# A change to a kernel

A Trainium2 kernel in raw Bass for eight cores. Each change is traced through the code before it is run; then its result is given, and at the end why.

## The inputs

From the reference program:

~~~python
kernel_name = 'mk_seq_postln_d1_jaxref_4096_dffe32'
def setup_inputs(seed: int = 0):
    np.random.seed(seed)
    _w = jnp.asarray
    def _L0_attn_setup():
        import jax, jax.numpy as jnp
        import numpy as np
        EMB_DIM = 4096
        N_HEADS = 32
        QKV_DIM = EMB_DIM // N_HEADS
        B, S = (4, 4096)
        key = jax.random.key(seed)
        ks = jax.random.split(key, 7)
        std = 1.0 / np.sqrt(EMB_DIM)
        x = jax.random.normal(ks[0], (B, S, EMB_DIM), dtype=jnp.float32)
        Wq = jax.random.normal(ks[1], (EMB_DIM, QKV_DIM, N_HEADS), dtype=jnp.float32) * std
        bq = jnp.zeros((QKV_DIM, N_HEADS), dtype=jnp.float32)
        Wk = jax.random.normal(ks[2], (EMB_DIM, QKV_DIM, 1), dtype=jnp.float32) * std
        bk = jnp.zeros((QKV_DIM, 1), dtype=jnp.float32)
        Wv = jax.random.normal(ks[3], (EMB_DIM, QKV_DIM, 1), dtype=jnp.float32) * std
        bv = jnp.zeros((QKV_DIM, 1), dtype=jnp.float32)
        return {'x': x, 'Wq': Wq, 'bq': bq, 'Wk': Wk, 'bk': bk, 'Wv': Wv, 'bv': bv}
    _L0_attn_in = _L0_attn_setup()
    def _L0_ffn_setup():
        import jax, jax.numpy as jnp
        import numpy as np
        SCALING = 32.0 / 16.0
        key = jax.random.key(seed)
        ks = jax.random.split(key, 7)
        B, T, D, O, R, E = (4, 2048, 4096, 4096, 16, 8)
        x = jax.random.normal(ks[0], (B, T, D), dtype=jnp.float32)
        base_W = jax.random.normal(ks[1], (O, D), dtype=jnp.float32) * D ** (-0.5)
        base_b = jax.random.normal(ks[2], (O,), dtype=jnp.float32) * 0.01
        router_W = jax.random.normal(ks[3], (2 * E - 1, D), dtype=jnp.float32) * D ** (-0.5)
        router_b = jax.random.normal(ks[4], (2 * E - 1,), dtype=jnp.float32) * 0.01
        A = jax.random.normal(ks[5], (E, R, D), dtype=jnp.float32) * D ** (-0.5)
        Bm = jax.random.normal(ks[6], (E, O, R), dtype=jnp.float32) * R ** (-0.5)
        assigned_idx = 0
        others = [i for i in range(E) if i != assigned_idx]
        expert_map = jnp.array([assigned_idx] * E + others, dtype=jnp.int32)
        return {'x': x, 'base_W': base_W, 'base_b': base_b, 'router_W': router_W, 'router_b': router_b, 'A': A, 'B': Bm, 'expert_map': expert_map}
    _L0_ffn_in = _L0_ffn_setup()
    _d = {
        "L0_attn_x": _L0_attn_in["x"],
        "L0_attn_Wq": _L0_attn_in["Wq"],
        "L0_attn_bq": _L0_attn_in["bq"],
        "L0_attn_Wk": _L0_attn_in["Wk"],
        "L0_attn_bk": _L0_attn_in["bk"],
        "L0_attn_Wv": _L0_attn_in["Wv"],
        "L0_attn_bv": _L0_attn_in["bv"],
        "L0_ffn_base_W": _L0_ffn_in["base_W"],
        "L0_ffn_base_b": _L0_ffn_in["base_b"],
        "L0_ffn_router_W": _L0_ffn_in["router_W"],
        "L0_ffn_router_b": _L0_ffn_in["router_b"],
        "L0_ffn_A": _L0_ffn_in["A"],
        "L0_ffn_B": _L0_ffn_in["B"],
        "L0_ffn_expert_map": _L0_ffn_in["expert_map"],
    }
    _x0 = _d["L0_attn_x"]
    _d["L0_attn_x"] = jax.random.normal(jax.random.fold_in(jax.random.key(seed), 1), (2, 8192, 4096), dtype=_x0.dtype)
    del _x0
    return _d
~~~

## The kernel

This version passes the check below. Parts that the changes do not touch are left out, as marked.

~~~python
from contextlib import ExitStack
import numpy as np
import ml_dtypes
import concourse.bass as bass
import concourse.mybir as mybir
from concourse.bass_utils import run_bass_kernel_spmd
F32 = mybir.dt.float32
BF16 = mybir.dt.bfloat16
I32 = mybir.dt.int32
AF = mybir.ActivationFunctionType
ALU = mybir.AluOpType
AX = mybir.AxisListType
NT = 2048
T = 16
NCH = 32
D = 4096
NHS = 16
HW = 256
SCALE_Q = 1.0 / float(np.sqrt(128.0))
EPS = 1e-5
NQP = 64
QC = 129
KO = NCH * QC
AHEAD = 7
SUMMED = 11
NSTEP = 8 * T
ZCOLS = 13 * HW
NJ = 6
def bf(a):
    return np.ascontiguousarray(a).astype(ml_dtypes.bfloat16)
class Sem:
    def __init__(self, nc, st, name):
        self.h = st.enter_context(nc.semaphore(name))
        self.n = 0
    def inc(self, instr, amount=1):
        instr.then_inc(self.h, amount)
        self.n += amount
        return self.n
class Ring:
    def __init__(self, nc, st, name, r):
        self.s = [Sem(nc, st, f"{name}{i}") for i in range(r)]
        self.r = r
        self.i = 0
    def issue(self, eng, out, in_):
        self.s[self.i % self.r].inc(eng.dma_start(out, in_), 16)
        self.i += 1
    def landed(self, eng, i):
        eng.wait_ge(self.s[i % self.r].h, 16 * (i // self.r + 1))
def ahead_order():
    order = [(0, 0), (0, 1), (1, 0), (1, 1)]
    for t in range(2, 12):
        order += [(0, t), (1, t)]
    assert len(order) == 24
    order += [(0, t) for t in range(12, 16)]
    order += [(1, t) for t in range(12, 16)]
    for h in range(2, AHEAD):
        order += [(h, t) for t in range(T)]
    return order
STEP_MMS = (15, 19, 18, 20, 17, 19, 20, 20)
def gemm_mms(n):
    more = 9 if n == 0 else -9 if n == NSTEP - 1 else 0
    return STEP_MMS[n % 8] + more
def beside_order():
    starts = [0]
    for n in range(NSTEP):
        starts.append(starts[-1] + gemm_mms(n))
    total = starts[-1] // NCH
    def at(mms):
        n = next((x for x in range(NSTEP) if starts[x + 1] > mms), NSTEP - 1)
        return n + (mms - starts[n]) / gemm_mms(n)
    left = {h: list(range(T)) for h in range(AHEAD, 12)}
    order = []
    h = AHEAD
    for j in range(total):
        s0, s1 = at(j * NCH), at((j + 1) * NCH)
        raw = [t for t in left[h] if s1 <= 8 * (t + 1) + 1 and h < SUMMED]
        has = [t for t in left[h] if s0 >= 8 * (t + 1) + 6]
        t = max(raw) if raw else min(has)
        left[h].remove(t)
        order.append((h, t, not raw))
        if not left[h]:
            h += 1
    assert h == 11, h
    return order, left[11]
BESIDE, REST = beside_order()
JOBS = [("z", h, t, False) for h, t in ahead_order()]
NA = len(JOBS)
JOBS += [("z", h, t, o) for h, t, o in BESIDE]
NB = len(JOBS)
AFTER = [("z", 11, t, True) for t in REST[:4]]
AFTER += [("ar", None, 0, True), ("z", 11, REST[4], True), ("ar", None, 1, True),
          ("z", 11, REST[5], True), ("ar", None, 2, True), ("ar", None, 3, True)]
assert len(REST) == 6
for _t in range(T):
    AFTER.append(("d", 12, _t, True))
    if _t + 4 < T:
        AFTER.append(("ar", None, _t + 4, True))
JOBS += AFTER
NJOB = len(JOBS)
RAW = {(h, t): not o for kind, h, t, o in JOBS if kind == "z"}
FIRST, FINAL = {}, {}
RAWEND = {}
STORE = {}
BY_ACT, BY_DVE, BY_AR = {}, {}, {}
for _k, (_kind, _h, _t, _o) in enumerate(JOBS):
    if _h is not None:
        FIRST.setdefault(_h, _k)
        FINAL[_h] = _k
        STORE[_k] = len(STORE)
    if _kind == "z":
        BY_ACT[_k] = len(BY_ACT)
        if not _o:
            RAWEND[_t] = _k
    elif _kind == "d":
        BY_DVE[_k] = len(BY_DVE)
    else:
        BY_AR[_k] = len(BY_AR)
NSTORE = len(STORE)
LAST_AR = max(BY_AR)
FIRST_U = tuple(range(24, 32)) + tuple(range(24))
SLOT = {h: h % 2 for h in range(14)}
SLOT[14], SLOT[15] = 2, 0
TURN = {}
for _h in range(NHS):
    TURN[_h] = sum(1 for g in range(_h) if SLOT[g] == SLOT[_h])
START = np.concatenate([[0], np.cumsum([gemm_mms(n) for n in range(NSTEP)])]).tolist()
def done_step(k):
    e = (k - NA + 1) * NCH
    return next(n for n in range(NSTEP) if START[n + 1] >= e)
W_BEFORE = {2: 2, 3: 8, 4: 20, 5: 33, 6: 46}
V_AFTER = {7: 0, 15: 1, 28: 2, 31: 3}
NZA = 8
W_TILE = {h: (done_step(FINAL[h - 2]) + 2) // 8 + 1 for h in (9, 10, 11, 12)}
assert max(W_TILE.values()) < T, W_TILE
SUM_AT = {9: W_TILE[9] + 1, 10: W_TILE[10] + 1}
Y8_FROM = 6
def row_home(t):
    if t < 6:
        return t
    return t - 6 if t < 12 else t - 4
SLOTS_U = (4, 9, 14, 19, 24, 29)
SLOTS_V = (10, 21)
PER = [0, 0, 7, 7, 7] + [8] * 9 + [3, 0]
assert sum(PER) == NJ * T
ROWS_AFTER = {0: [3], 1: [4], 2: [5], 3: [6, 7], 4: [8], 5: [9], 6: [10], 7: [11], 8: [12],
              9: [13], 10: [14], 11: [15]}
def build_program():
    nc = bass.Bass("TRN2", target_bir_lowering=False, dynamic_dma_scratch_size=4096)
    def dram(name, shape, dt=F32, kind="ExternalInput"):
        return nc.dram_tensor(name, shape, dt, kind=kind).ap()
# ... lines 151 to 163 left out
    y_d = dram("y", [NT, D], F32, "ExternalOutput")
    z_d = dram("z", [NT, ZCOLS], BF16, "Internal")
    qd_d = dram("qd", [2, 128 * 2048], BF16, "Internal")
    p = np.arange(128)
# ... lines 168 to 175 left out
    iota_h = nc.inline_tensor(bf(np.tile(io.reshape(1, 120), (128, 1))), "c_iota")
    st = ExitStack()
    with st:
        st.enter_context(nc.allow_low_precision(reason="sums in float32, rounded once as stored"))
        mk = lambda name: Sem(nc, st, name)
        base0 = ((nc.sbuf_base + 31) // 32) * 32
        top = nc.sbuf_usable_end
        mem = {}
        def place(at, *what):
            for name, n, dt in what:
                sz = n * (2 if dt is BF16 else 4)
                mem[name] = nc.alloc_sbuf_tensor_at(name, [128, n], dt, offset=at)
                at += (sz + 31) // 32 * 32
            assert at <= top, (what[-1][0], at, top)
            return at
        at = place(base0, ("xT", T * D, BF16))
        wat = at
        at = place(at, ("w0", NCH * HW, BF16), ("w1", NCH * HW, BF16))
        at = place(at, ("wr", SUMMED * HW, BF16), ("std", T, F32), ("ep2", T, F32),
                   ("p2", 2048, BF16))
        place(at - 4096, ("bqs", 32, F32))
        place(at - 4096, ("bn2", T * 54, F32), ("mv2", 2 * T, F32), ("ln2", T, F32),
              ("rs2", T, F32), ("nmn", T, F32), ("nm2", T, F32))
        regQ = at
        at = place(regQ, ("qk", T * 256, BF16))
        place(regQ, *[(f"wqs{i}", 2048, BF16) for i in range(4)])
        regT = at
        at = place(regT + 8192, ("wqk", NCH * 258, BF16), ("wv", NCH * 128, BF16),
                   ("biasqk", 256, F32))
        regV = at
        at = place(regV, ("vT", NT, BF16))
        place(at, *[(f"za{i}", HW, BF16) for i in range(NZA)])
        at = place(at, *[(f"zo{i}", HW, BF16) for i in range(4)])
        b1 = place(regT, ("qe0", 2048, BF16), ("qe1", 2048, BF16), ("p0", 2048, BF16),
                   ("p1", 2048, BF16), ("p3", 2048, BF16), ("vm0", 512, BF16),
                   ("vm1", 512, BF16), ("e0", 128, F32), ("ou0", 128, F32),
                   ("ql", 128, BF16), ("qh", 128, BF16))
        wvat = regT + 8192 + NCH * 258 * 2
        assert b1 <= wvat
        b1 = place(wvat, *[(f"km{i}{x}", 128, BF16) for i in range(2) for x in range(2)],
                   ("qm0", 128, BF16), ("qm1", 128, BF16), ("nm", 128, BF16),
                   ("nmsw", 128, BF16), ("tq0", 128, BF16), ("tq1", 128, BF16))
        after_attention = b1
        place(b1, ("t1q", 128, F32))
        b1 = place(b1, ("e1", 128, F32), ("ou1", 128, F32), ("rc", 64, F32))
        place(b1, ("x4", 512, F32))
        b1 = place(b1, ("sq", 2048, BF16))
        assert b1 <= wvat + NCH * 128 * 2
        b1 = place(b1, ("oneh", 128, BF16), ("ouh", 128, BF16), ("oneb", 128, BF16),
                   ("sx0", 128, BF16), ("sx1", 128, BF16))
        assert b1 <= regV, (b1, regV)
        place(at, ("sr0", 512, BF16), ("sr1", 256, BF16), ("var1", T, F32), ("lnv", T, F32),
              ("rst", T, F32))
        place(at + 2048, ("idm", 128, BF16), ("idf", 128, F32),
              ("sel", 6, F32), ("sxn", T, F32), ("epsc", 1, F32), ("bvc", 1, F32),
              ("bqc", 1, F32), ("kmx", 1, F32), ("kmn", 1, F32))
        c1 = place(regT, ("btb", D, BF16), ("bb8", D, BF16))
        regC = c1
        c1 = place(regC, ("arw", NCH * 143, BF16))
        c1 = place(c1, ("ars0", 143, F32), ("ars1", 143, F32), ("ars2", 143, F32))
        assert c1 <= after_attention, (c1, after_attention)
        c2 = place(regV, ("rbb", 15, F32), ("iota", 120, BF16), ("emi", 15, I32), ("emf", 15, F32),
                   ("oh", 120, F32),
                   ("lg0", 15, F32), ("lg1", 15, F32), ("nmx0", 1, F32), ("nmx1", 1, F32),
                   ("er0", 15, F32), ("er1", 15, F32), ("sme0", 1, F32), ("sme1", 1, F32),
                   ("rcp", 1, F32), ("m8", 8, F32), ("rest", 15, F32), ("ps", 15, F32),
                   ("w8x", 120, F32), ("w8", 8, F32), ("hb0", 128, BF16), ("hb1", 128, BF16))
        assert c2 <= regV + 2 * NT, (c2, regV)
        place(regC, ("w2", NCH * HW, BF16))
        f1 = regC + NCH * HW * 2
        place(f1, ("tm0", 512, F32), ("tm1", 512, F32), *[(f"yo{i}", 512, F32) for i in range(3)])
        w2at = regC
        w12n = (w2at - (wat + NCH * HW * 2)) // 2 + NCH * HW
# ... lines 249 to 254 left out
        pS = [st.enter_context(nc.psum_tensor(f"pS{i}", [128, 1024], F32)).ap() for i in range(2)]
        pN = st.enter_context(nc.psum_tensor("pN", [128, 512], F32)).ap()
        pM = st.enter_context(nc.psum_tensor("pM", [128, 512], F32)).ap()
        pF = [st.enter_context(nc.psum_tensor(f"pF{i}", [128, 512], F32)).ap() for i in range(2)]
# ... lines 259 to 261 left out
        W = [m[f"w{i}"].rearrange("p (c n) -> p c n", c=NCH) for i in range(3)]
        wqk_n = NCH * 258
        def wqk(c):
            return bass.AP(mem["wqk"], c * QC, [[wqk_n, 128], [KO + c * 128 - c * QC, 2], [1, QC]])
# ... lines 266 to 270 left out
        QE = [m["qe0"], m["qe1"]]
        PB = [m["p0"], m["p1"], m["p2"], m["p3"]]
        KM = [[m["km00"], m["km01"]], [m["km10"], m["km11"]]]
        QM = [m["qm0"], m["qm1"]]
        low_, high_ = m["sel"][:, 0:1], m["sel"][:, 1:2]
        m4_ = [m["sel"][:, 2 + j:3 + j] for j in range(4)]
        def oT(t):
            return qk[:, t, 0:128]
        def hwT(t):
            return qk[:, t, 128:256]
        def slab(h, lo, hi):
            if h in (13, 14):
                return bass.AP(w12h, (h - 13) * (w12n - NCH * HW) + lo * HW,
                               [[w12n, 128], [HW, hi - lo], [1, HW]])
            return W[SLOT[h]][:, lo:hi, :]
        def w12(c):
            return bass.AP(w12h, c * HW, [[w12n, 128], [w12n - NCH * HW, 2], [1, HW]])
        s_id = mk("s_id"); s_idm = mk("s_idm"); s_bq = mk("s_bq"); s_bqr = mk("s_bqr"); s_bqp = mk("s_bqp")
        s_bqk = mk("s_bqk"); s_bv = mk("s_bv"); s_kv = mk("s_kv"); s_wv = mk("s_wv"); s_one = mk("s_one")
        s_x = [mk(f"s_x{t}") for t in range(T)]
        s_x0 = [mk(f"s_x0_{j}") for j in range(2)]
        s_w = [[mk(f"s_w{i}_{j}") for j in range(4)] for i in range(3)]
        r_wq = Ring(nc, st, "s_wq", 4)
        s_wqr = mk("s_wqr")
        s_wr = mk("s_wr")
        s_eye = mk("s_eye")
        s_g = mk("s_g"); s_ge = mk("s_ge"); s_gd = mk("s_gd"); s_ga = mk("s_ga")
        s_bd = mk("s_bd")
        r_z = Ring(nc, st, "s_z", 4)
        r_za = Ring(nc, st, "s_za", NZA)
        s_q = mk("s_q"); s_qe = mk("s_qe"); s_vq = mk("s_vq"); s_ve = mk("s_ve")
        s_qz = mk("s_qz"); s_pz = mk("s_pz"); s_zd = mk("s_zd")
        s_km = mk("s_km"); s_vm = mk("s_vm"); s_qx = [mk(f"s_qx{i}") for i in range(2)]; s_s = mk("s_s")
        s_ex = mk("s_ex"); s_nd = mk("s_nd"); s_xt = mk("s_xt"); s_tr = mk("s_tr")
        s_xp = mk("s_xp"); s_sh = mk("s_sh"); s_qm = mk("s_qm")
        s_pp = mk("s_pp"); s_oh = mk("s_oh"); s_qd = [mk(f"s_qd{i}") for i in range(2)]
        s_dv = mk("s_dv"); s_mn = mk("s_mn"); s_sx = mk("s_sx"); s_ot = mk("s_ot"); s_fold = mk("s_fold")
        s_sq = mk("s_sq"); s_vr = mk("s_vr"); s_vs = mk("s_vs"); s_lnv = mk("s_lnv")
        s_std = mk("s_std"); s_v = mk("s_v")
        s_ar = mk("s_ar"); s_bt = mk("s_bt"); s_c3 = mk("s_c3"); s_b8 = mk("s_b8")
        s_nmx = mk("s_nmx"); s_er = mk("s_er"); s_hw = mk("s_hw"); s_ht = mk("s_ht")
        s_hte = mk("s_hte")
        s_u = mk("s_u"); s_vv = mk("s_vv"); s_ue = mk("s_ue"); s_vve = mk("s_vve")
        s_c = mk("s_c"); s_ct = mk("s_ct"); s_ca = mk("s_ca")
        s_row = [[mk(f"s_row{t}_{i}") for i in range(2)] for t in range(6)]
        s_mv = mk("s_mv"); s_l2 = mk("s_l2"); s_r2 = mk("s_r2"); s_n2 = mk("s_n2")
        s_y = mk("s_y"); s_yv = mk("s_yv"); r_y = Ring(nc, st, "s_yd", 3); r_y8 = Ring(nc, st, "s_y8", 8)
        def w_landed(eng, h, j):
            eng.wait_ge(s_w[SLOT[h]][j].h, 16 * (TURN[h] + 1))
        def evicted(eng, k):
            if k in BY_ACT:
                eng.wait_ge(s_ge.h, BY_ACT[k] + 1)
            elif k in BY_DVE:
                eng.wait_ge(s_gd.h, BY_DVE[k] + 1)
            else:
                eng.wait_ge(s_ga.h, BY_AR[k] + 1)
        def corr_jobs(t):
            return range(sum(PER[:t]), sum(PER[:t + 1]))
        with nc.Block() as blk:
            @blk.gpsimd
            def _(g):
                def load_w(h):
                    s = SLOT[h]
                    if h >= 2:
                        before = [x for x in range(h) if SLOT[x] == s][-1]
                        g.wait_ge(s_g.h, FINAL[before] + 1)
                        if before < SUMMED:
                            g.wait_ge(s_wr.h, 8 * (before + 1))
                    for j in range(4):
                        load_quarter(h, j)
                def load_quarter(h, j):
                    s_w[SLOT[h]][j].inc(g.dma_start(slab(h, 8 * j, 8 * j + 8),
                                                    wt_d[h, :, 8 * j:8 * j + 8, :]), 16)
# ... lines 344 to 349 left out
                def load_x(t):
                    for i in range(2):
                        s_x[t].inc(g.dma_start(xT[:, t, 16 * i:16 * i + 16, :],
                                               xt_d[t, :, 2048 * i:2048 * i + 2048]), 16)
# ... lines 354 to 368 left out
                for i in range(NQP):
# ... lines 370 to 374 left out
                    c, half = i // 2, i % 2
                    r_wq.issue(g, m[f"wqs{i % 4}"], wq_d[c, :, half * 2048:half * 2048 + 2048])
                load_w(7)
                g.wait_ge(s_wqr.h, NQP)
# ... lines 379 to 381 left out
                def km(a):
                    if a >= 2:
                        g.wait_ge(s_s.h, 8 * (a - 1))
                    k_ = qk[:, a, 128:256]
                    s_km.inc(g.tensor_scalar(out=KM[a % 2][0], in0=k_, scalar1=low_, scalar2=high_,
                                             op0=ALU.mult, op1=ALU.add))
                    s_km.inc(g.tensor_scalar(out=KM[a % 2][1], in0=k_, scalar1=high_, scalar2=low_,
                                             op0=ALU.mult, op1=ALU.add))
# ... lines 390 to 399 left out
                for i in range(2):
                    dst = bass.AP(mem[f"vm{i}"], 16, [[512, 128], [132, 4], [32, 4], [1, 4]])
                    s_pz.inc(g.memset(dst, 1.0))
                g.wait_ge(s_pz.h, 6)
                def vm(H):
                    a, hf = H // 2, H % 2
                    if H >= 2:
                        g.wait_ge(s_nd.h, 4 * (H - 1))
                    dst = bass.AP(mem[f"vm{H % 2}"], 0, [[512, 128], [132, 4], [32, 4], [1, 4]])
                    src = vT[:, a * 128:a * 128 + 128].rearrange(
                        "p (g f s j) -> p f s g j", g=4, f=2, s=4)[:, hf]
                    s_vm.inc(g.tensor_copy(dst, src))
                def merge(a):
                    q_ = qk[:, a, 0:128]
# ... lines 414 to 429 left out
                def spread_sx(a):
                    if a >= 2:
                        g.wait_ge(s_mn.h, a - 1)
                    s_sx.inc(g.tensor_copy(m[f"sx{a % 2}"],
                                           m["sxn"][:, a:a + 1].to_broadcast([128, 128])))
# ... lines 435 to 463 left out
                for i in range(NJ * T):
                    t, j = i // NJ, i % NJ
                    if j == 0:
                        g.wait_ge(s_row[t % 6][0].h, 16 * (t // 6 + 1))
                    if j == 3:
                        g.wait_ge(s_row[t % 6][1].h, 16 * (t // 6 + 1))
                    g.wait_ge(s_ct.h, i + 1)
                    piece = rows[t][:, j * 512:j * 512 + 512]
                    s_ca.inc(g.tensor_tensor(piece, m[f"tm{i % 2}"], piece, ALU.add))
            @blk.sync
            def _(sy):
                s_idm.inc(sy.dma_start(idm, id_h.ap()), 16)
                def store_z(k):
                    kind, h, t, o = JOBS[k]
                    evicted(sy, k)
                    ring, zo = (r_za, f"za{k % NZA}") if k < NA else (r_z, f"zo{(STORE[k] - NA) % 4}")
                    ring.issue(sy, z_d[t * 128:t * 128 + 128, h * HW:h * HW + HW], m[zo])
                for k in range(NA):
                    store_z(k)
                    if k == 0:
                        s_bv.inc(sy.dma_start(m["bvc"], bv_d.unsqueeze(1)), 16)
                    if k == 40:
                        s_id.inc(sy.dma_start(idf, idf_h.ap()), 16)
                        s_id.inc(sy.dma_start(m["sel"], sel_h.ap()), 16)
                        s_bq.inc(sy.dma_start(m["bqs"], bq_d), 16)
                        s_bqk.inc(sy.dma_start(m["biasqk"][:, 128:256],
                                               bk_d.unsqueeze(0).to_broadcast([128, 128])), 16)
                def q_out(a, hf):
                    sy.wait_ge(s_qm.h, 2 * a + hf + 1)
                    if a >= 1:
                        sy.wait_ge(s_qx[hf].h, 16 * a)
                    dst = bass.AP(qd_d.tensor, hf * 128 * 2048,
                                  [[16 * 2048, 8], [2048 + 128, 16], [1, 128]])
                    s_qd[hf].inc(sy.dma_start(dst, QM[hf]), 16)
                def q_in(a, hf):
                    sy.wait_ge(s_qd[hf].h, 16 * (a + 1))
                    if a >= 1:
                        sy.wait_ge(s_s.h, 8 * (a - 1) + 4 * hf + 4)
                    src = qd_d[hf, :].rearrange("(p n) -> p n", p=128)
                    s_qx[hf].inc(sy.dma_start(QE[hf], src), 16)
                sy.wait_ge(s_qz.h, 2)
                for hf in range(2):
                    dst = qd_d[hf, :].rearrange("(p n) -> p n", p=128)
                    s_zd.inc(sy.dma_start(dst, QE[hf]), 16)
                sy.wait_ge(s_zd.h, 32)
                for hf in range(2):
# ... lines 510 to 513 left out
                for a in range(T - 1):
                    q_moves += [(8 * a + 3, q_out, a + 1, 0), (8 * a + 3, q_out, a + 1, 1),
                                (8 * a + 4, q_in, a + 1, 0), (8 * a + 8, q_in, a + 1, 1)]
                for k in range(NA, NB):
                    while q_moves and done_step(k) >= q_moves[0][0]:
                        _, move, a, hf = q_moves.pop(0)
                        move(a, hf)
                    if k == NB - 3:
                        assert not q_moves
                        sy.wait_ge(s_vm.h, 2 * T)
                        s_c3.inc(sy.dma_start(m["iota"], iota_h.ap()), 16)
                        s_c3.inc(sy.dma_start(m["rbb"], rb_d.unsqueeze(0).to_broadcast([128, 15])), 16)
                        s_c3.inc(sy.dma_start(m["emi"], em_d.unsqueeze(0).to_broadcast([128, 15])), 16)
                    store_z(k)
                for k in range(NB, NJOB):
                    if k in STORE:
                        store_z(k)
                for i in range(NA - NZA, NA):
                    r_za.landed(sy, i)
                for i in range(NSTORE - NA - 4, NSTORE - NA):
                    r_z.landed(sy, i)
                def load_row(t):
                    if t < 6:
                        sy.wait_ge(s_vv.h, t + 1)
                    elif t < 12:
                        sy.wait_ge(s_y.h, 8 * (t - 6) + 8)
                    else:
                        sy.wait_ge(s_vv.h, t - 3)
                    r = slice(t * 128, t * 128 + 128)
                    s_row[t % 6][0].inc(sy.dma_start(rows[t][:, 0:1536], z_d[r, 0:1536]), 16)
                    s_row[t % 6][1].inc(sy.dma_start(rows[t][:, 1536:ZCOLS], z_d[r, 1536:ZCOLS]), 16)
                def store_y(t):
                    for q in range(8):
                        dst = y_d[t * 128:t * 128 + 128, q * 512:q * 512 + 512]
                        if t < Y8_FROM:
                            sy.wait_ge(s_y.h, 8 * t + q + 1)
                            r_y.issue(sy, dst, m[f"yo{(8 * t + q) % 3}"])
                        elif t < T - 1:
                            sy.wait_ge(s_y.h, 8 * t + q + 1)
                            r_y8.issue(sy, dst, y8[q])
                        else:
                            if q % 2 == 0:
                                sy.wait_ge(s_y.h, 8 * t + q // 2 + 1)
                            else:
                                sy.wait_ge(s_yv.h, q // 2 + 1)
                            r_y8.issue(sy, dst, y8[q])
                load_row(0)
                load_row(1)
# ... lines 562 to 566 left out
                for i in range(Y8_FROM * 8 - 3, Y8_FROM * 8):
                    r_y.landed(sy, i)
                for i in range((T - 1 - Y8_FROM) * 8, (T - Y8_FROM) * 8):
                    r_y8.landed(sy, i)
            @blk.tensor
            def _(te):
                def mm(k, c):
                    kind, h, t, o = JOBS[k]
                    out = pF[k % 2]
                    if c == 0:
# ... lines 577 to 584 left out
                    if k == 0 and c % 16 == 0:
                        te.wait_ge(s_x0[c // 16].h, 16)
                    if h is not None and k == FIRST[h]:
                        if c % 8 == 0:
                            w_landed(te, h, c // 8)
# ... lines 590 to 608 left out
                def values(gq):
                    bank = pN if gq % 2 == 0 else pM
                    if gq == 0:
                        te.wait_ge(s_wv.h, 32)
                    if gq >= 2:
                        te.wait_ge(s_ve.h, gq - 1)
                    for c in range(NCH):
                        ins = te.matmul(bank.rearrange("p (t n) -> p t n", t=4), wv[:, c, :],
                                        xT[:, 4 * gq:4 * gq + 4, c, :],
                                        start=(c == 0), stop=(c == NCH - 1))
                    s_vq.inc(ins)
# ... lines 620 to 671 left out
                def turn_e(H):
                    te.wait_ge(s_xt.h, H + 1)
                    if H == 0:
                        te.wait_ge(s_id.h, 32)
                        te.wait_ge(s_ve.h, 4)
                    elif H % 2 == 0:
                        te.wait_ge(s_ot.h, H // 2)
                    elif H >= 3:
                        te.wait_ge(s_vs.h, H // 2)
                    else:
                        te.wait_ge(s_dv.h, 1)
                    s_tr.inc(te.transpose(pM[:, 0:128], m[f"e{H % 2}"], idf))
                def mean_o(a):
                    te.wait_ge(s_dv.h, 2 * a + 2)
                    te.wait_ge(s_oh.h, 2 * a + 2)
                    te.wait_ge(s_sx.h, a + 1)
                    if a == 0:
                        te.wait_ge(s_idm.h, 16)
                    te.matmul(pM[:, 0:128], m["oneh"], m["ouh"], start=True, stop=False)
                    s_mn.inc(te.matmul(pM[:, 0:128], m[f"sx{a % 2}"], idm, start=False, stop=True))
                def var_x(a, after):
                    te.wait_ge(s_sq.h, a + 1)
                    te.wait_ge(s_dv.h, after)
                    te.matmul(pM[:, 0:1], m["sr1"][:, 0:128], m["oneb"][:, 0:1],
                              start=True, stop=False)
                    s_vr.inc(te.matmul(pM[:, 0:1], m["sr1"][:, 128:256], m["oneb"][:, 0:1],
                                       start=False, stop=True))
                def turn_h(t):
                    te.wait_ge(s_hw.h, t + 1)
                    if t >= 1:
                        te.wait_ge(s_hte.h, t)
                    else:
                        te.wait_ge(s_vs.h, T)
                    s_ht.inc(te.matmul(pM[:, 0:128], m[f"hb{t % 2}"], idm, start=True, stop=True))
# ... lines 706 to 750 left out
                def unit_u(t):
                    out = pF[t % 2]
                    if t < 2:
                        evicted(te, NJOB - 2 + t)
                        assert (NJOB - 2 + t) % 2 == t % 2
                    else:
                        te.wait_ge(s_ue.h, t - 1)
                    for x in range(NCH):
                        c = x if t else FIRST_U[x]
                        if t == 0:
                            if c % 8 == 0:
# ... lines 762 to 773 left out
                def unit_v(t):
                    out = pV[t % 2][:, 0:HW]
                    if t == 0:
                        te.wait_ge(s_xt.h, 2 * T)
                    elif t == 1:
                        te.wait_ge(s_hte.h, T)
                    else:
                        te.wait_ge(s_vve.h, t - 1)
                    for c in range(NCH):
# ... lines 783 to 792 left out
                def corr(i):
                    t, j = i // NJ, i % NJ
                    bank = pC[i % 4]
                    if i >= 4:
                        te.wait_ge(s_ct.h, i - 3)
                    else:
                        te.wait_ge(s_ex.h, 2 * NSTEP)
                    raw = [x for x in range(2) if RAW[(2 * j + x, t)]]
                    parts = [(0, 2, bool(raw))] if len(raw) != 1 else \
                        [(1 - raw[0], 2 - raw[0], False), (raw[0], raw[0] + 1, True)]
                    for x0, x1, fix in parts:
                        here = bank[:, x0 * HW:x1 * HW]
                        cols = slice(j * 512 + x0 * HW, j * 512 + x1 * HW)
                        ins = te.matmul(here, hwT(t), m["btb"][:, cols], start=True, stop=not fix)
                        if fix:
                            ins = te.matmul(here, oT(t), WRt[:, cols], start=False, stop=True)
                    s_c.inc(ins)
                def slot(t, q):
                    todo = corr_jobs(t)
                    if q < len(todo):
                        corr(todo[q])
                te.wait_ge(s_wr.h, 8 * SUMMED)
                unit_u(0)
                unit_u(1)
                unit_v(0)
                unit_v(1)
                for t in range(2, T):
                    unit_u(t)
                    unit_v(t)
            @blk.scalar
            def _(sc):
                def evict_z(k):
                    sc.wait_ge(s_g.h, k + 1)
                    if k < NA:
                        zo = m[f"za{k % NZA}"]
                        if k >= NZA:
                            r_za.landed(sc, k - NZA)
                    else:
                        i = STORE[k] - NA
                        zo = m[f"zo{i % 4}"]
                        if i == 0:
                            for x in range(NA - NZA, NA):
                                r_za.landed(sc, x)
                        if i >= 4:
                            r_z.landed(sc, i - 4)
                    s_ge.inc(sc.activation(zo, pF[k % 2][:, 0:HW], AF.Copy))
                def evict_v(gq):
                    if gq == 0:
                        sc.wait_ge(s_bv.h, 16)
                    sc.wait_ge(s_vq.h, gq + 1)
                    bank = pN if gq % 2 == 0 else pM
                    s_ve.inc(sc.activation(vT[:, gq * 512:gq * 512 + 512], bank, AF.Identity,
                                           bias=m["bvc"]))
                for k in range(NA):
                    evict_z(k)
                    if k in V_AFTER:
                        evict_v(V_AFTER[k])
                def expo(n):
                    sc.wait_ge(s_s.h, n + 1)
                    if n >= 4:
                        sc.wait_ge(s_nd.h, n - 3)
                    for x in range(2):
                        s_ex.inc(sc.activation(PB[n % 4][:, x * 1024:x * 1024 + 1024], pS[x],
                                               AF.Exp, scale=SCALE_Q))
                def deviation(a):
                    sc.wait_ge(s_vs.h, a + 1)
                    s_lnv.inc(sc.activation(m["lnv"][:, a:a + 1], m["var1"][:, a:a + 1], AF.Ln,
                                            bias=m["epsc"], scale=1.0 / D))
                    sc.wait_ge(s_lnv.h, a + 1)
                    s_std.inc(sc.activation(m["std"][:, a:a + 1], m["lnv"][:, a:a + 1], AF.Exp,
                                            scale=0.5))
                    s_std.inc(sc.activation(m["rst"][:, a:a + 1], m["lnv"][:, a:a + 1], AF.Exp,
                                            scale=-0.5))
                k = NA
                for n in range(NSTEP):
                    a, i = n // 8, n % 8
# ... lines 869 to 872 left out
                    if i == 2 and a >= 2:
                        deviation(a - 2)
                assert k == NB
                def router_exp(t):
                    sc.wait_ge(s_nmx.h, t + 1)
                    s_er.inc(sc.activation(m[f"er{t % 2}"], m[f"lg{t % 2}"], AF.Exp,
                                           bias=m[f"nmx{t % 2}"], accum_out=m[f"sme{t % 2}"]))
                def copy_h(t):
                    sc.wait_ge(s_ht.h, t + 1)
                    s_hte.inc(sc.activation(hwT(t), pM[:, 0:128], AF.Copy))
                deviation(T - 2)
                for k in range(NB, NJOB):
                    kind, h, t, o = JOBS[k]
                    if kind == "z":
                        evict_z(k)
# ... lines 888 to 924 left out
            def _(v):
                def put(ins):
                    s_v.inc(ins)
                def own():
                    v.wait_ge(s_v.h, s_v.n)
                def eye(h):
                    w_landed(v, h, (2 * h) // 8)
                    if h == 0:
                        v.wait_ge(s_idm.h, 16)
                    if h in (13, 14):
                        at_ = bass.AP(w12h, (h - 13) * (w12n - NCH * HW) + 2 * h * HW,
                                      [[w12n, 128], [HW + 128, 2], [1, 128]])
                    else:
                        at_ = bass.AP(mem[f"w{SLOT[h]}"], 2 * h * HW,
                                      [[NCH * HW, 128], [HW + 128, 2], [1, 128]])
                    s_eye.inc(v.tensor_tensor(at_, at_, idm.unsqueeze(1).to_broadcast([128, 2, 128]),
                                              ALU.add))
                def sum_w(h, j):
                    if j == 0:
                        v.wait_ge(s_eye.h, h + 1)
                        for q in range(4):
                            w_landed(v, h, q)
                    src = W[SLOT[h]][:, :, 64 * j:64 * j + 64].rearrange("p c n -> p n c")
                    s_wr.inc(v.reduce_sum(WRt[:, h * HW + 64 * j:h * HW + 64 * j + 64], src,
                                          axis=AX.X), 2)
                def sum_eighth(h, j):
                    if j == 0:
                        v.wait_ge(s_eye.h, h + 1)
                        for q in range(4):
                            w_landed(v, h, q)
                    src = W[SLOT[h]][:, :, 32 * j:32 * j + 32].rearrange("p c n -> p n c")
                    s_wr.inc(v.reduce_sum(WRt[:, h * HW + 32 * j:h * HW + 32 * j + 32], src,
                                          axis=AX.X))
# ... lines 958 to 982 left out
                def prep(a):
                    q_, k_ = qk[:, a, 0:128], qk[:, a, 128:256]
                    put(v.tensor_reduce(m["kmx"], k_, axis=AX.X, op=ALU.max, negate=True))
                    put(v.tensor_reduce(m["kmn"], k_, axis=AX.X, op=ALU.min, negate=True))
                    own()
                    put(v.tensor_scalar(out=m["t1q"], in0=q_, scalar1=m["kmx"], scalar2=None,
                                        op0=ALU.mult))
                    own()
                    put(v.scalar_tensor_tensor(m["nm"], q_, m["kmn"], m["t1q"], ALU.mult, ALU.min))
                    own()
                    put(v.stream_shuffle(m["nmsw"], m["nm"], swap))
                    own()
                    put(v.tensor_scalar(out=m["tq0"], in0=m["nmsw"], scalar1=high_, scalar2=None,
                                        op0=ALU.mult))
                    put(v.tensor_scalar(out=m["tq1"], in0=m["nmsw"], scalar1=low_, scalar2=None,
                                        op0=ALU.mult))
                    own()
                    s_qm.inc(v.scalar_tensor_tensor(QM[0], q_, low_, m["tq0"], ALU.mult, ALU.add))
                    s_qm.inc(v.scalar_tensor_tensor(QM[1], q_, high_, m["tq1"], ALU.mult, ALU.add))
                def bounds(a):
                    k_ = qk[:, a, 128:256]
                    put(v.tensor_reduce(m["kmx"], k_, axis=AX.X, op=ALU.max, negate=True))
                    put(v.tensor_reduce(m["kmn"], k_, axis=AX.X, op=ALU.min, negate=True))
                def shift(a):
                    q_ = qk[:, a, 0:128]
                    own()
                    put(v.tensor_scalar(out=m["t1q"], in0=q_, scalar1=m["kmx"], scalar2=None,
                                        op0=ALU.mult))
                    own()
                    put(v.scalar_tensor_tensor(m["nm"], q_, m["kmn"], m["t1q"], ALU.mult, ALU.min))
                    own()
                    if a >= 2:
                        v.wait_ge(s_qm.h, 2 * a)
                    s_sh.inc(v.stream_shuffle(m["nmsw"], m["nm"], swap))
# ... lines 1017 to 1030 left out
                                             ALU.add))
                    if t == 2:
                        eye(7)
                    if t == 10:
                        eye(8)
                    if t in (3, 5, 7, 9):
                        sum_w(7, (t - 3) // 2)
                    if t in (11, 13):
                        sum_w(8, (t - 11) // 2)
                    if t == 12:
                        v.wait_ge(s_qe.h, T - 3)
                        v.wait_ge(s_ve.h, 4)
                        prep(0)
                v.wait_ge(s_qe.h, T)
                for i in range(NA - NZA, NA):
                    r_za.landed(v, i)
                def extract(H):
                    v.wait_ge(s_nd.h, 4 * H + 4)
                    own()
                    s_xp.inc(v.tensor_tensor(m["x4"].rearrange("p (d j) -> p j d", j=4),
                                             pN.rearrange("p (j d) -> p j d", j=4),
                                             m["sel"][:, 2:6].unsqueeze(2).to_broadcast([128, 4, 128]),
                                             ALU.mult))
                    v.wait_ge(s_xp.h, H + 1)
                    s_xt.inc(v.reduce_sum(m[f"e{H % 2}"],
                                          m["x4"].rearrange("p (d j) -> p d j", j=4), axis=AX.X))
                def div(H):
                    a, hf = H // 2, H % 2
                    v.wait_ge(s_tr.h, H + 1)
                    both = pM[:, 0:128].rearrange("p (g c) -> p g c", g=4)
                    rc = m["rc"].rearrange("p (g c) -> p g c", g=4)
# ... lines 1062 to 1070 left out
                def finish_o(a):
                    v.wait_ge(s_mn.h, a + 1)
                    s_ot.inc(v.tensor_tensor(oT(a), m[f"ou{a % 2}"], pM[:, 0:128], ALU.add))
                def fold(a):
                    v.wait_ge(s_ot.h, a + 1)
                    v.wait_ge(s_g.h, RAWEND[a] + 1)
                    s_fold.inc(v.tensor_tensor(xT[:, a, :, :], xT[:, a, :, :],
                                               oT(a).unsqueeze(1).to_broadcast([128, NCH, 128]),
                                               ALU.add))
                def squares(a):
# ... lines 1081 to 1085 left out
                    for i in range(2):
# ... lines 1087 to 1094 left out
                        if i == 0:
                            put(v.tensor_tensor(half, sq[:, 0:512], sq[:, 512:1024], ALU.add))
                        else:
                            put(v.tensor_tensor(sq[:, 0:512], sq[:, 0:512], sq[:, 512:1024],
                                                ALU.add))
# ... lines 1100 to 1106 left out
                def variance(a):
                    v.wait_ge(s_vr.h, a + 1)
                    s_vs.inc(v.tensor_copy(m["var1"][:, a:a + 1], pM[:, 0:1]))
# ... lines 1110 to 1231 left out
                def norm(t):
                    own()
                    s_mv.inc(v.bn_aggr(m["mv2"][:, 2 * t:2 * t + 2], bn2[:, t, :]))
                    v.wait_ge(s_mv.h, 2 * t + 1)
                    s_mv.inc(v.tensor_scalar(out=m["nmn"][:, t:t + 1], in0=m["mv2"][:, 2 * t:2 * t + 1],
                                             scalar1=-1.0, scalar2=None, op0=ALU.mult))
                def corr_a(i):
                    t, j = i // NJ, i % NJ
                    v.wait_ge(s_c.h, i + 1)
                    if i >= 2:
                        v.wait_ge(s_ca.h, i - 1)
                    s_ct.inc(v.scalar_tensor_tensor(m[f"tm{i % 2}"], m["bb8"][:, j * 512:j * 512 + 512],
                                                    m["std"][:, t:t + 1], pC[i % 4],
                                                    ALU.mult, ALU.add))
                def corr_b(i):
                    t, j = i // NJ, i % NJ
                    v.wait_ge(s_ca.h, i + 1)
                    put(v.bn_stats(bn2[:, t, 6 * j:6 * j + 6], rows[t][:, j * 512:j * 512 + 512]))
                def end_u(t):
                    v.wait_ge(s_u.h, t + 1)
                    dst = rows[t][:, 13 * HW:15 * HW]
                    s_ue.inc(v.scalar_tensor_tensor(dst, m["bb8"][:, 13 * HW:15 * HW],
                                                    m["std"][:, t:t + 1], pF[t % 2],
                                                    ALU.mult, ALU.add))
                    v.wait_ge(s_ue.h, t + 1)
                    put(v.bn_stats(bn2[:, t, 42:48], dst))
                def end_v(t):
                    v.wait_ge(s_vv.h, t + 1)
                    dst = rows[t][:, 15 * HW:16 * HW]
                    s_vve.inc(v.scalar_tensor_tensor(dst, m["bb8"][:, 15 * HW:16 * HW],
                                                     m["std"][:, t:t + 1], pV[t % 2][:, 0:HW],
                                                     ALU.mult, ALU.add))
                    v.wait_ge(s_vve.h, t + 1)
                    put(v.bn_stats(bn2[:, t, 48:54], dst))
                def home_free(t):
                    if t < 6:
                        v.wait_ge(s_vv.h, t + 1)
                    elif t < 12:
                        v.wait_ge(s_y.h, 8 * (t - 6) + 8)
                    else:
                        v.wait_ge(s_vv.h, t - 3)
# ... lines 1273 to 1338 left out
def kernel(**inputs):
    x, shared = _stage(inputs)
    nc = build_program()
    in_maps = []
    for c in range(8):
        xc = x[c * NT:(c + 1) * NT]
        xt = np.ascontiguousarray(xc.reshape(T, 128, 32, 128).transpose(0, 3, 2, 1))
        in_maps.append(dict(shared, xt=xt.reshape(T, 128, D)))
    res = run_bass_kernel_spmd(nc, in_maps, core_ids=list(range(8)))
    out = np.concatenate([np.asarray(res.results[c]["y"]) for c in range(8)], axis=0)
    out = out.reshape(16384, 32, 128).transpose(0, 2, 1)
    return np.ascontiguousarray(out).reshape(2, 8192, D).astype(np.float32)
~~~

## The check

Each version is built for the chip and then run in the instruction-level simulator with its race detector on. The run must end, and the outputs must be finite and agree with the reference within bounds. A version can fail by a data race, a semaphore race, a deadlock, NaN or inf, wrong values, a read of memory that it has not written, or a refusal by the build. The simulator fills memory that was never written with NaN and refuses most reads of bytes that still belong to an earlier tile.

## Change 1, to the kernel above

~~~diff
--- before.py
+++ after.py
@@ -56,6 +56,7 @@
     for h in range(2, AHEAD):
         order += [(h, t) for t in range(T)]
     return order
+PAIRED = range(4, 24, 2)
 STEP_MMS = (15, 19, 18, 20, 17, 19, 20, 20)
 def gemm_mms(n):
     more = 9 if n == 0 else -9 if n == NSTEP - 1 else 0
@@ -130,6 +131,15 @@
 W_BEFORE = {2: 2, 3: 8, 4: 20, 5: 33, 6: 46}
 V_AFTER = {7: 0, 15: 1, 28: 2, 31: 3}
 NZA = 8
+ZA = {}
+_n = [0] * NZA
+for _k in range(NA):
+    if _k not in PAIRED:
+        _n[_k % NZA] += 1
+        ZA[_k] = (_k % NZA, 16 * _n[_k % NZA])
+        if _k - 1 in PAIRED:
+            ZA[_k - 1] = ZA[_k]
+            assert JOBS[_k][1:3] == (1, JOBS[_k - 1][2]) and JOBS[_k - 1][1] == 0
 W_TILE = {h: (done_step(FINAL[h - 2]) + 2) // 8 + 1 for h in (9, 10, 11, 12)}
 assert max(W_TILE.values()) < T, W_TILE
 SUM_AT = {9: W_TILE[9] + 1, 10: W_TILE[10] + 1}
@@ -205,6 +215,7 @@
         regV = at
         at = place(regV, ("vT", NT, BF16))
         place(at, *[(f"za{i}", HW, BF16) for i in range(NZA)])
+        place(at, *[(f"zp{i}", 2 * HW, BF16) for i in range(NZA // 2)])
         at = place(at, *[(f"zo{i}", HW, BF16) for i in range(4)])
         b1 = place(regT, ("qe0", 2048, BF16), ("qe1", 2048, BF16), ("p0", 2048, BF16),
                    ("p1", 2048, BF16), ("p3", 2048, BF16), ("vm0", 512, BF16),
@@ -297,7 +308,7 @@
         s_g = mk("s_g"); s_ge = mk("s_ge"); s_gd = mk("s_gd"); s_ga = mk("s_ga")
         s_bd = mk("s_bd")
         r_z = Ring(nc, st, "s_z", 4)
-        r_za = Ring(nc, st, "s_za", NZA)
+        s_za = [mk(f"s_za{i}") for i in range(NZA)]
         s_q = mk("s_q"); s_qe = mk("s_qe"); s_vq = mk("s_vq"); s_ve = mk("s_ve")
         s_qz = mk("s_qz"); s_pz = mk("s_pz"); s_zd = mk("s_zd")
         s_km = mk("s_km"); s_vm = mk("s_vm"); s_qx = [mk(f"s_qx{i}") for i in range(2)]; s_s = mk("s_s")
@@ -317,6 +328,9 @@
         s_y = mk("s_y"); s_yv = mk("s_yv"); r_y = Ring(nc, st, "s_yd", 3); r_y8 = Ring(nc, st, "s_y8", 8)
         def w_landed(eng, h, j):
             eng.wait_ge(s_w[SLOT[h]][j].h, 16 * (TURN[h] + 1))
+        def za_landed(eng, k):
+            i, n = ZA[k]
+            eng.wait_ge(s_za[i].h, n)
         def evicted(eng, k):
             if k in BY_ACT:
                 eng.wait_ge(s_ge.h, BY_ACT[k] + 1)
@@ -476,8 +490,14 @@
                 def store_z(k):
                     kind, h, t, o = JOBS[k]
                     evicted(sy, k)
-                    ring, zo = (r_za, f"za{k % NZA}") if k < NA else (r_z, f"zo{(STORE[k] - NA) % 4}")
-                    ring.issue(sy, z_d[t * 128:t * 128 + 128, h * HW:h * HW + HW], m[zo])
+                    dst = z_d[t * 128:t * 128 + 128, h * HW:h * HW + HW]
+                    if k >= NA:
+                        r_z.issue(sy, dst, m[f"zo{(STORE[k] - NA) % 4}"])
+                    elif k - 1 in PAIRED:
+                        s_za[k % NZA].inc(sy.dma_start(z_d[t * 128:t * 128 + 128, 0:2 * HW],
+                                                       m[f"zp{k % NZA // 2}"]), 16)
+                    elif k not in PAIRED:
+                        s_za[k % NZA].inc(sy.dma_start(dst, m[f"za{k % NZA}"]), 16)
                 for k in range(NA):
                     store_z(k)
                     if k == 0:
@@ -529,7 +549,7 @@
                     if k in STORE:
                         store_z(k)
                 for i in range(NA - NZA, NA):
-                    r_za.landed(sy, i)
+                    za_landed(sy, i)
                 for i in range(NSTORE - NA - 4, NSTORE - NA):
                     r_z.landed(sy, i)
                 def load_row(t):
@@ -826,13 +846,13 @@
                     if k < NA:
                         zo = m[f"za{k % NZA}"]
                         if k >= NZA:
-                            r_za.landed(sc, k - NZA)
+                            za_landed(sc, k - NZA)
                     else:
                         i = STORE[k] - NA
                         zo = m[f"zo{i % 4}"]
                         if i == 0:
                             for x in range(NA - NZA, NA):
-                                r_za.landed(sc, x)
+                                za_landed(sc, x)
                         if i >= 4:
                             r_z.landed(sc, i - 4)
                     s_ge.inc(sc.activation(zo, pF[k % 2][:, 0:HW], AF.Copy))
@@ -1043,7 +1063,7 @@
                         prep(0)
                 v.wait_ge(s_qe.h, T)
                 for i in range(NA - NZA, NA):
-                    r_za.landed(v, i)
+                    za_landed(v, i)
                 def extract(H):
                     v.wait_ge(s_nd.h, 4 * H + 4)
                     own()
~~~

### Trace

1. The hunks in order.
   - `PAIRED = range(4, 24, 2)`: job numbers 4, 6, ..., 22.
   - `ZA`, `_n`: a table from job number to (semaphore index, target), with an assertion on `JOBS`.
   - `place(at, zp0..zp3)`: four [128, 512] BF16 tensors at the address of `za0`.
   - `r_za`, a ring of eight, becomes the list `s_za` of eight semaphores.
   - `za_landed(eng, k)` waits by the table.
   - `store_z`: paired even jobs issue nothing; the odd job after one stores 512 columns from `zp`; other early jobs store as before.
   - Four waits (end of the sync stores, two in `evict_z`, one on Vector) move to `za_landed`.

2. Do the paired jobs have the shape that the store assumes? `ahead_order` gives k=0 (0,0), 1 (0,1), 2 (1,0), 3 (1,1). Then `order += [(0, t), (1, t)]` for t=2..11 gives k=4 (0,2), k=5 (1,2), k=12 (0,6), k=13 (1,6), k=22 (0,11), k=23 (1,11). `JOBS[_k][1:3]` is (h, t), so at k=5 it is (1, 2), equal to `(1, JOBS[4][2])`, and `JOBS[4][1]` is 0. All ten assertions hold. Jobs 24 to 31 are single tiles of heads 0 and 1 at t=12..15 and are not in the range. NA is 24+8+80=112.

3. Addresses. Let B be `at` after `vT`. Each `za` is 256×2=512 bytes, so `za{i}` is at B+512i and ends at B+4096 for i=7. Each `zp` is 1024 bytes, a multiple of 32, so `zp{i}` is at B+1024i and covers `za{2i}` and `za{2i+1}`. The last ends at B+4096 too. The return value of the `zp` placement is discarded, so `zo` stays at B and `at` becomes B+2048; `sr0` and what follows it keep their places, and `idm` stays at `at + 2048`, which is B+4096. No byte past the old extent is used.

4. Which half is read for which job? `k % NZA // 2` parses as `(k % 8) // 2`. For k=5 it is 2: `zp2` covers `za4` and `za5`, written by jobs 4 and 5 through `zo = m[f"za{k % NZA}"]`. For k=9 it is 0: `za0`, `za1`, jobs 8 and 9. For k=23 it is 3: `za6`, `za7`, jobs 22 and 23. The low half is the even job, head 0, and the destination `z_d[..., 0:2 * HW]` has head 0 in columns 0..255 and head 1 in 256..511. The order matches, and source and destination are both [128, 512] BF16. A plain same-type copy on the sync queue needs no cast. The lines that build `m` are left out; the other placed names are read from `m` in the same form. The bytes are written under `za` and read under `zp`, and overlap by address is how this pool is laid out already (`zo` on `za`, `wqs` on `qk`).

5. Can the wide store read the first half early? `store_z(5)` runs `evicted(sy, 5)`, which waits `s_ge >= 6`. `s_ge` is raised by one per ScalarE eviction in `evict_z`, six of them by then, and the ScalarE queue is strict FIFO. `store_z(4)` has already waited `s_ge >= 5` on the same sequencer, since `evicted(sy, k)` stands before the branch. Both halves are complete before the transfer is issued. The same holds at k=23: `s_ge >= 24`.

6. The counts. Slot 5: jobs 5, 13, 21, 29, ... give 16, 32, 48, 64. Slot 1: jobs 1, 9, 17, 25 give 16, 32, 48, 64. Slot 0: job 0 gives 16; 8 and 16 are paired; job 24 gives 32. Slot 2: job 2 gives 16, then 26 gives 32. Slot 4: jobs 4, 12, 20 are paired, so job 28 gives 16. Slot 6: job 30 gives 16, as 6, 14, 22 are paired. In `store_z` the increment goes to `s_za[k % NZA]` in exactly the branches where k is unpaired, so the real value follows `_n`. At the end slot 1 holds 14×16=224, slot 0 has 1+11 stores and 192, slot 4 has 11 and 176; `ZA[104..111]` hold those totals.

7. Reuse of the buffers. `evict_z(8)` writes `za0` after `za_landed(0)`, `s_za[0] >= 16`. `evict_z(12)` writes `za4`, half of `zp2`; it waits `ZA[4]`, set by `ZA[_k - 1] = ZA[_k]` to (5, 16), the whole wide store of job 5. `evict_z(13)` waits the same. `evict_z(16)` writes `za0` after `ZA[8]` = (1, 32), the wide store of job 9. `evict_z(24)` waits `ZA[16]` = (1, 48), job 17. `evict_z(28)` waits `ZA[20]` = (5, 48), job 21. `evict_z(30)` waits `ZA[22]` = (7, 48), where slot 7 counts 7, 15, 23. From job 32 on each slot waits its own store. No write meets an unread half.

8. Can two transfers in flight fill one wait between them? The Trainium skill's DMA page warns that two DMAs sharing one semaphore can satisfy a wait before the first has landed. For slot 5, store 13 is issued only after `s_ge >= 14`, hence after `evict_z(13)`, which waited `s_za[5] >= 16`. For slot 0, store 24 needs `evict_z(24)`, which stands behind `evict_z(8)` and its wait for 16 on the same engine. For slot 4, job 28 is the first increment; store 36 needs `evict_z(36)`, which waits `ZA[28]` = (4, 16). Each semaphore has at most one transfer outstanding.

9. Could a wait run ahead of its producer? `evict_z(12)` needs store 5, which needs evictions 4 and 5, both earlier on ScalarE. `evict_z(8)` needs store 0. For evictions below NA the nearest distance is from eviction k+8 to the store of k+1, seven jobs back, so no cycle forms there. The sync queue issues nothing for job 4 and moves on to wait for 5. The added actions at k==0 and k==40 do not concern the pairs.

10. Later readers. Before the rows are read, sync waits `za_landed` for 104..111, which are eight slots at their final totals; every wide store is counted in those totals, so columns 0..511 of t=2..11 have landed before `load_row`. `evict_z` at i==0 and Vector before `extract` wait the same eight values, covering `zo` and `sr0` laid over `za`. In DRAM, heads 0 and 1 are written once per tile and the wide store covers just its two tiles. Rows 0, 1 and 12..15 still go through the single-width branch.

11. Leftovers. Every printed use of `r_za` is replaced. The eight semaphore names and their number are as the ring made them. `_n` and `_k` at module level clash with nothing printed that is read later. Omitted lines cannot be checked for another use of the ring.

12. Weighing. The riskiest new access is the 512-column read of `zp` beside the later write of its even half; it is closed by `ZA[_k - 1] = ZA[_k]` together with `za_landed(sc, k - NZA)`, and before it by `evicted(sy, k)`. No race, cycle, missing write or space growth was found, so the forecast is that the version passes.

Verdict before the run: it passes the check (chance of passing: 95 in 100).

### Result

The version read memory that it had not written, or went out of bounds.

~~~text
RuntimeError: Attempt to read data for sbuf tensor zp2_76 (id: 39) accessed memory that's potentially conflicting with
  - za4_70 (line 197, 
~~~

## Trying a fix

The message, cut after "line 197" (which belongs to `za4_70`), refuses a read of `zp2_76` because its bytes conflict with `za4_70`. `evict_z(4)` and `evict_z(5)` write `za4` and `za5`; `store_z(5)` then reads the same bytes as `m[f"zp{k % NZA // 2}"]`, which is `zp2`, a tensor that nothing ever writes. The waits are in order, but the bytes belong to another placed tensor. The added `zp` placement with that read set it off; the reads of `zp3`, `zp0` and `zp1` have the same slip. A repair can supply one tensor through which both single evictions and single or double stores go. One `za` of `NZA * HW` columns, cut by slices, does so for all slots, without ownership passing between handles as paired and unpaired jobs alternate.

~~~diff
--- before.py
+++ after.py
@@ -215,6 +215,5 @@
         regV = at
         at = place(regV, ("vT", NT, BF16))
-        place(at, *[(f"za{i}", HW, BF16) for i in range(NZA)])
-        place(at, *[(f"zp{i}", 2 * HW, BF16) for i in range(NZA // 2)])
+        place(at, ("za", NZA * HW, BF16))
         at = place(at, *[(f"zo{i}", HW, BF16) for i in range(4)])
         b1 = place(regT, ("qe0", 2048, BF16), ("qe1", 2048, BF16), ("p0", 2048, BF16),
@@ -496,7 +495,8 @@
                     elif k - 1 in PAIRED:
                         s_za[k % NZA].inc(sy.dma_start(z_d[t * 128:t * 128 + 128, 0:2 * HW],
-                                                       m[f"zp{k % NZA // 2}"]), 16)
+                                                       m["za"][:, (k % NZA - 1) * HW:(k % NZA + 1) * HW]), 16)
                     elif k not in PAIRED:
-                        s_za[k % NZA].inc(sy.dma_start(dst, m[f"za{k % NZA}"]), 16)
+                        s_za[k % NZA].inc(sy.dma_start(
+                            dst, m["za"][:, k % NZA * HW:(k % NZA + 1) * HW]), 16)
                 for k in range(NA):
                     store_z(k)
@@ -845,5 +845,5 @@
                     sc.wait_ge(s_g.h, k + 1)
                     if k < NA:
-                        zo = m[f"za{k % NZA}"]
+                        zo = m["za"][:, k % NZA * HW:(k % NZA + 1) * HW]
                         if k >= NZA:
                             za_landed(sc, k - NZA)
~~~

Every early eviction and store now names `za`, so a wide store reads bytes written through its own tensor. The extent stays 8 × 256 × 2 = 4096 bytes at the same address, and no wait or count changes. `zo` and `sr0` still take the bytes only after the eight final totals. The new risks are a left-out line that names `za0` to `za7`, or a slice that the left-out definition of `m` does not allow; `m["sel"]` is sliced in the same way, so both are small. Chance of passing: 92 in 100.

The patched version passed the check.

The run confirms that stores and evictions which share `za` pass, wide ones included; the patched version was not run on a chip. Addresses, waits and counts are those of the failing version, so the program moves the same bytes as before and the patch only quiets the check. It adds no order and gives up nothing of the change: all ten pairs keep their one wide store. No hunk was run alone.

## Why change 1 failed

The rule comes from the stated check: the simulator refuses most reads of bytes that still belong to an earlier tile. It keeps track of which placed tensor wrote the bytes, so an equal address and a finished write are not enough.

Before the change these lines were protected because `evict_z` wrote and `store_z` read under one name, `za{k % NZA}`.

The waits on `s_ge` and the table `ZA` already gave the wide store the right bytes, so a chip should not be harmed (not run on a chip).

The trace in hindsight. Step 4 went wrong. It had the deciding fact, "The bytes are written under `za` and read under `zp`", and closed it with "overlap by address is how this pool is laid out already (`zo` on `za`, `wqs` on `qk`)". In those two examples each tensor is written under its own name before it is read under that name: `evict_z` writes `zo` before `store_z` reads it, and `r_wq.issue` loads `wqs`. The overlay there reuses space; `zp` passes data across names. A search for a writer of `zp` in the diff finds none, and the check's stated refusal then decides.

Step 12 named the right access but closed it by order alone, with `ZA[_k - 1] = ZA[_k]`, which says nothing of ownership. Its finding that there was no missing write is false under this check, since no line writes `zp` under its own name. The addresses of step 3 and the counts of steps 6 to 8 hold on recount, and the patched version keeps them.

To carry over. When a change adds a second SBUF tensor at an address already in use, find the instruction that writes it under its own name before its first read. If the data arrives under another tensor's name, this simulator refuses most reads of it, however well ordered they are; slices of one tensor are accepted.
